# A change to a kernel

A Trainium2 kernel in raw Bass. Each change is traced through the code before it is run; then its result is given, and at the end why.

## The inputs

The reference program's inputs, by name, type and shape:

~~~text
x: float32 [4, 64, 128, 128]
L0_conv_w_embed: float32 [64, 128]
L0_conv_g1: float32 [128]
L0_conv_b1: float32 [128]
L0_conv_w_qkv: float32 [128, 384]
L0_conv_conv_w0: float32 [64, 1, 3, 3]
L0_conv_conv_b0: float32 [64]
L0_conv_conv_w1: float32 [64, 1, 3, 3]
L0_conv_conv_b1: float32 [64]
L0_conv_w_proj: float32 [128, 128]
L0_conv_b_proj: float32 [128]
L0_conv_g2: float32 [128]
L0_conv_b2: float32 [128]
L0_conv_w_fc1: float32 [128, 512]
L0_conv_b_fc1: float32 [512]
L0_conv_w_fc2: float32 [512, 128]
L0_conv_b_fc2: float32 [128]
L0_conv_w_out: float32 [128, 64]
L0_ffn_router_w: float32 [128, 8]
L0_ffn_router_b: float32 [8]
L0_ffn_expert_w: float32 [8, 128, 128]
L0_ffn_expert_b: float32 [8, 128]
~~~

## The kernel

This version passes the check below. Parts that the changes do not touch are left out, as marked.

~~~python
from contextlib import ExitStack
import concourse.bass as bass
from concourse import mybir
F32 = mybir.dt.float32
FP16 = mybir.dt.float16
ALU = mybir.AluOpType
ACT = mybir.ActivationFunctionType
AX = mybir.AxisListType
P = 128
B, C0, H, W = 4, 64, 128, 128
C = 2 * C0
NBR = 2
HB = C // 2
NH = 4
D = HB // NH
SS = 4
# ... lines 17 to 19 left out
KC = WT // P
FF = 4 * C
NF = FF // P
E = 8
E_ACT = 4
U = NH * KC
CATQ = 4
PAIRS = 4 * D
MAXROW = 96
MAXUNIT = 1024.0
# ... lines 30 to 36 stand in the diff
        self.q = k % CATQ
        self.w = 4 * it + (k - NW * self.branch)
        self.g = b * (NBR * NW) + 4 * it + k
        before = [b * NW + (self.w if self.branch == br else NW * self.branch) for br in range(NBR)]
        self.conv_free = (2 * DMA * before[0], DMA * before[1])
        self._quads = b * (NBR * NW // 4) + it
        self._k = k
    def fills(self, back):
        return self._quads + (self._k - back) // 4 + 1
# ... lines 46 to 58 left out
def lookahead(eng, n, u, body):
    stages(eng, n, u, 2, lambda steps: body(*steps))
class Slot:
    def __init__(self, b, it, s, loop):
        def stage(ahead):
            c = s + ahead
            n = NBR * NW
            inside = loop or 0 <= c < n
            window = Window(b, it, c) if inside else None
            count = window.g if inside else b * n + min(max(c, 0), n)
            return window, count
# ... lines 70 to 75 stand in the diff
def pipeline(eng, b, body):
    for s in range(-3, 1):
        body(Slot(b, 0, s, False))
    with eng.Fori(0, 7) as it:
        for k in range(1, 5):
            body(Slot(b, it, k, True))
# ... lines 82 to 88 left out
def build(nc, x, w_embed, g1, b1, w_qkv, conv_w0, conv_b0, conv_w1, conv_b1, w_proj, b_proj, g2, b2,
# ... lines 90 to 96 left out
    with ExitStack() as ctx:
        def sb(name, shape, dt=F32):
            return ctx.enter_context(nc.sbuf_tensor(name, shape, dt))
        def sem(name):
            return ctx.enter_context(nc.semaphore(name))
        imgT = sb("imgT", [P, TOK])
        att0 = sb("att0", [P, TOK])
        work = sb("work", [P, 12288])
        vaug = sb("vaug", [P, 4, KC, NH, 32])
        parts = sb("parts", [P, 2, 2, WT], FP16)
        o_sb = sb("o_sb", [P, WT])
# ... lines 108 to 114 stand in the diff
        ident = sb("ident", [P, P])
        wemb = sb("wemb", [P, 2, C])
        wpr = sb("wpr", [P, NBR, C])
        wprc = sb("wprc", [P, C])
        wout = sb("wout", [P, P])
        cw = sb("cw", [P, NBR, 9])
        cb = sb("cb", [P, NBR])
        cols = sb("cols", [P, 10 + NF])
        mx = sb("mx", [P, 2, 32])
        mxh = sb("mxh", [P, U], FP16)
        mxb = sb("mxb", [2 * U, P], FP16)
        rec = sb("rec", [P, KC, NH])
        rec_wide = sb("rec_wide", [P, WT])
        stat = sb("stat", [P, 2, 8, 6])
        mv = sb("mv", [P, 2, 8, 2])
        lnr = sb("lnr", [P, 2, 4, 8])
        konst = sb("konst", [P, 6, 8])
        G1, B1, G2, B2, BP, BF2 = (cols[:, i:i + 1] for i in range(6))
        BF1 = [cols[:, 10 + i:11 + i] for i in range(NF)]
        EPS6, EPS5, NHALF, NEG1 = (konst[:, i, :] for i in range(4))
        RANK = konst[:, 5, :]
        workb = work[:, :].bitcast(FP16)
# ... lines 137 to 144 stand in the diff
        cxo = work[C0:P, 4096:5120].rearrange("p (q n) -> p q n", q=2)
        c_hT = work[:, 5120:7168].rearrange("p (q n) -> p q n", q=4)
        c_nh, c_mT, c_hfin = work[:, 7168:7680], work[:, 7680:8192], work[:, 8192:8704]
        fc1 = work[:, 8704:9216]
        fc2 = work[:, 9216:9728].rearrange("p (f n) -> p f n", f=NF)
        c_g = work[:, 9728:11776].rearrange("p (f n) -> p f n", f=NF)
# ... lines 151 to 163 left out
        bank = [ps[:, i, :] for i in range(8)]
        SM, ST, O, X0, X1, X2 = bank[0:2], bank[2:4], bank[4], bank[5], bank[6], bank[7]
        EA, TB = bank[0:4], bank[4:6]
        CH, CT1, CT2, CF, CM, CY = bank[0], bank[1], bank[2], bank[3:5], bank[5], bank[6]
        DT, DL, DB, DY = bank[0:2], bank[2][:, 0:E * G8], bank[3], [ps[:, 4:6, :], ps[:, 6:8, :]]
# ... lines 169 to 185 stand in the diff
        a_e, a_tr = sem("a_embedded"), sem("a_turned")
        c_h, c_t1, c_t2 = sem("c_h"), sem("c_turned"), sem("c_turned_back")
        c_f1, c_f2, c_y = sem("c_fc1"), sem("c_fc2"), sem("c_y")
        d_tr, d_lg, d_gt = sem("d_turned"), sem("d_logits"), sem("d_gates_turned")
        d_bm, d_y = sem("d_bias_made"), sem("d_experts")
# ... lines 191 to 197 left out
        s_vte, s_vke, s_mxe = sem("vT_stored"), sem("v_by_key_stored"), sem("max_stored")
# ... lines 199 to 207 left out
        s_red, s_mh, s_mxs = sem("tile_max"), sem("max_high"), sem("max_split")
        s_lo, s_rec, s_att = sem("low_part"), sem("recip_done"), sem("att_stored")
        s_rw = sem("recip_widened")
        n_bn, n_mv, a_bn, a_mv = sem("n_stats"), sem("n_moments"), sem("a_stats"), sem("a_moments")
# ... lines 212 to 220 left out
        s_id, s_kset = sem("identity_set"), sem("fixed_rows_set")
        s_cv, s_cvc = sem("conv_done"), sem("conv_step")
        n_ln, n_rs, a_ln, a_rs = sem("n_ln_step"), sem("n_rstd"), sem("a_ln_step"), sem("a_rstd")
# ... lines 224 to 229 left out
        ENGINES = 5
        def settle(eng):
            eng.sem_inc(s_settled, 1)
        def phase_end(eng, n):
            settle(eng)
            eng.drain().then_inc(s_phase, 1)
            eng.wait_ge(s_phase, ENGINES * n)
            settle(eng)
        n_weights = 38
        def start_up(eng, owns):
            for start, sems in owns.items():
                for s in sems:
                    eng.sem_inc(s, start)
        def qk_view(win):
            if win.branch == 0:
                return imgT[:, :].rearrange("p (h m c) -> p h m c", m=NW, c=SS)[:, :, win.w, :]
            return imgT[:, bass.ds(win.w * WT, WT)].rearrange("p (y a c) -> p a y c", y=SS, a=2)
        def half_view(win, a):
            if win.branch == 0:
                return imgT[:, :].rearrange("p (h m c) -> p h m c", m=NW, c=SS)[:, 63 * a:63 * a + 65, win.w, :]
            return imgT[:, bass.ds(win.w * WT, WT)].rearrange("p (y c) -> p y c", y=SS)[:, :, 63 * a:63 * a + 65]
        def vt_psum(win, a):
            lo = 1 - a
            if win.branch == 0:
                return X1[:, 0:264].rearrange("p (y c) -> p y c", c=SS)[:, lo:lo + 65, :]
            return X1[:, 0:264].rearrange("p (y c) -> p y c", y=SS)[:, :, lo:lo + 65]
# ... lines 256 to 258 left out
        def _(sp):
            start_up(sp, SP_OWNS)
            def load(dst, src):
                sp.dma_start(dst, src).then_inc(s_w, DMA)
            sp.wait_ge(s_set, 1)
            for h in range(2):
                load(wemb[C0 * h:C0 * h + C0, h, :], w_embed)
            load(wout[:, C0:P], w_out)
            load(wprc[:, :], w_proj)
            for br in range(NBR):
                load(wqk[:, br, 0:HB], w_qkv[:, HB * br:HB * br + HB])
                load(wqk[:, br, HB:P], w_qkv[:, C + HB * br:C + HB * br + HB])
                for a in range(2):
                    load(wv[:, br, a, HB * a:HB * a + HB], w_qkv[:, 2 * C + HB * br:2 * C + HB * br + HB])
                    load(cw[HB * a:HB * a + HB, br, :],
                         (conv_w0, conv_w1)[br].rearrange("c o y s -> c (o y s)"))
                    load(cb[HB * a:HB * a + HB, br:br + 1], (conv_b0, conv_b1)[br].rearrange("(c o) -> c o", o=1))
                for j in range(NH):
                    load(wpr[32 * j:32 * j + D, br, :], w_proj[HB * br + D * j:HB * br + D * j + D, :])
            for i, v in enumerate((g1, b1, g2, b2, b_proj, b_fc2)):
                load(cols[:, i:i + 1], v.rearrange("(c o) -> c o", o=1))
            for f in range(NF):
                load(cols[:, 10 + f:11 + f], b_fc1[P * f:P * f + P].rearrange("(c o) -> c o", o=1))
            def n_load(s, q):
                sp.dma_start(rows_in[:, q], x_rows[bass.ds(s * G8, G8)].rearrange("c h m -> h c m")) \
                    .then_inc(n_ld[q], DMA)
            def n_store(s, q):
                sp.wait_ge(n_nm, s + 3)
# ... lines 287 to 302 stand in the diff
                with sp.Fori(0, NW // 8) as it:
                    for q in range(4):
                        for h in range(2):
                            i = it * 8 + 2 * q + h
                            if h == 0:
                                sp.wait_ge(a_e, b * NW + i + 2)
                                settle(sp)
                            sp.dma_start(xa[C0 * h:C0 * h + C0, q, :],
                                         xn_d[bass.ds(b * C0, C0), bass.ds(i * SS, SS), :]
# ... lines 312 to 322 stand in the diff
                        settle(sp)
                    for j in range(NH):
                        if t.P:
                            for side, cat in ((0, qcat), (1, kcat)):
                                for half in range(2):
                                    s = parts[HB * side + D * j:HB * side + D * j + D, t.P.q % 2, :, :]
# ... lines 329 to 335 stand in the diff
                            if t.L.branch == 0:
                                for a in range(2):
                                    sp.dma_start(conv0_d[b, 16 * a:16 * a + 16, :, bass.ds(t.L.w * 16, 16)]
                                                 .rearrange("i c x -> c i x"),
                                                 cv_out[HB * a:HB * a + HB, :].rearrange("p (i x) -> p i x", x=16)) \
                                        .then_inc(s_cvd0, DMA)
                            else:
                                sp.dma_start(conv1_d[b, t.L.w].rearrange("a c n -> (a c) n"), cv_out[:, :]) \
                                    .then_inc(s_cvd1, DMA)
                pipeline(sp, b, slot)
                sp.wait_ge(s_cvd0, (b + 1) * (NW * 2 * DMA) + DMA)
                settle(sp)
                sp.wait_ge(s_cvd1, (b + 1) * (NW * DMA) + DMA)
# ... lines 349 to 352 left out
                def c_load(i, q):
# ... lines 354 to 356 left out
                    sp.dma_start(cx[0:HB, 1, q, :], conv0_d[b, i]).then_inc(c_ld[q], DMA)
                    sp.dma_start(cx[HB:P, 1, q, :].rearrange("p (a n) -> p a n", a=2),
                                 conv1_d[b, i].rearrange("a c n -> c a n")).then_inc(c_ld[q], DMA)
                def c_store(i, q):
                    sp.wait_ge(c_xo, b * NW + i + 2)
                    settle(sp)
                    sp.dma_start(x2_d[bass.ds(b * C0, C0), bass.ds(i * SS, SS), :].rearrange("c y m -> c (y m)"),
                                 cxo[:, q % 2, :]).then_inc(c_st[q % 2], DMA)
# ... lines 365 to 372 left out
                for q in range(2):
                    sp.wait_ge(c_st[q], (b + 1) * (DMA * NW // 2) + DMA)
# ... lines 375 to 379 left out
            def d_store(s, q):
                sp.wait_ge(d_out, G8 // 2 * (s + 1) + 3)
                settle(sp)
                sp.dma_start(out_rows[bass.ds(s * G8, G8)].rearrange("c h w -> h c w"), d_acc[:, q]) \
                    .then_inc(d_st[q], DMA)
# ... lines 385 to 388 left out
            for t in range(G8):
                sp.dma_start(d_eb[E * t:E * t + E, t, :], expert_b).then_inc(d_w, DMA)
# ... lines 391 to 394 left out
            with sp.Fori(0, STEPS // 2 - 1) as it:
                for q in range(2):
                    sp.wait_ge(d_bi, 2 * (it * 2 + q) + 3)
# ... lines 398 to 402 left out
            for q in range(2):
                sp.wait_ge(d_st[q], DMA * (STEPS // 2 + 1))
                settle(sp)
        @block.tensor
        def _(pe):
            start_up(pe, PE_OWNS)
            phase_end(pe, 1)
            pe.wait_ge(s_w, DMA * n_weights)
            pe.wait_ge(s_id, 2)
            pe.wait_ge(s_qs, 1)
            with pe.Fori(0, B) as b:
                def a_step(steps):
                    cur, _, new = steps
                    if new:
# ... lines 417 to 419 left out
                        for t in range(4):
                            mm = pe.matmul(EA[new.k % 4][:, P * t:P * t + P], xa[:, new.k // 2, P * t:P * t + P],
                                           wemb[:, new.k % 2, :], start=True, stop=True)
                        mm.then_inc(a_e, 1)
                    if cur:
                        n = b * NW + cur.i
                        pe.wait_ge(a_nm, n + 5)
                        pe.wait_ge(a_ev, n + 1)
                        for t in range(4):
                            mm = pe.transpose(TB[cur.k % 2][:, P * t:P * t + P],
                                              ihat[:, cur.k % 2, P * t:P * t + P], ident[:, :])
# ... lines 431 to 441 stand in the diff
                def scores(t, u):
                    i, j = u // NH, u % NH
                    if u == 0:
                        pe.wait_ge(s_mrow, DMA * (t.nT + 2))
                    pe.wait_ge(s_exp, U * t.nT + u + 1)
                    pe.matmul(ST[u % 2], kcat[0:MAXROW + 2, t.T.q, j, P * i:P * i + P],
                          qcat[0:MAXROW + 2, t.T.q, j, :],
                              start=True, stop=True).then_inc(s_st, 1)
                def values(win, n, g):
                    if g == 0:
                        pe.wait_ge(s_vke, n + 2)
                        pe.wait_ge(s_oev, n + 1)
                    pe.wait_ge(s_exp, U * n + NH * g + NH + 2)
                    for j in range(NH):
                        mm = pe.matmul(O[32 * j:32 * j + 32, :], vaug[:, win.q, 2 * (g % 2) + g // 2, j, :],
                                       probs[:, (NH * g + j) % 8, :], start=(g == 0), stop=(g == KC - 1),
# ... lines 458 to 468 stand in the diff
                        pe.matmul(X0, wqk[:, t.P.branch, :], qk_view(t.P), start=True, stop=True) \
                            .then_inc(s_qk, 1)
                    for k in range(U):
                        if t.T:
# ... lines 473 to 478 stand in the diff
                            pe.wait_ge(s_vte, t.nP + 1)
                            pe.wait_ge(s_att, t.nF + 1)
                            for a in range(2):
                                mm = pe.matmul(vt_psum(t.P, a), wv[:, t.P.branch, a, :], half_view(t.P, a),
                                               start=(a == 0), stop=(a == 1), skip_group_check=True)
                            mm.then_inc(s_vt, 1)
                        if k % NH == 1 and k > 1 and t.T:
                            values(t.T, t.nT, k // NH - 1)
                        if k == 7 and t.F:
                            pe.wait_ge(s_oev, t.nF + 2)
                            pe.wait_ge(s_lo, t.nP + (2 if t.P else 1))
                            pe.wait_ge(s_rec, t.nF + 1)
                            for c in range(KC):
                                mm = pe.transpose(X0[:, P * c:P * c + P], o_sb[:, P * c:P * c + P], ident[:, :])
                            mm.then_inc(s_ot, 1)
                        if k == 7 and t.P:
                            pe.wait_ge(s_vte, t.nP + 2)
                            pe.wait_ge(s_mxe, t.nR + (2 if t.R else 1))
                            pe.wait_ge(s_vke, t.nP + 1)
                            for i in range(2):
                                mm = pe.transpose(X2[:, P * i:P * i + P], v_own[:, P * i:P * i + P], ident[:, :])
                            mm.then_inc(s_vk, 1)
                        if k == 11 and t.F:
                            pe.wait_ge(s_rw, t.nF + 1)
                            pe.wait_ge(s_vte, t.nP + (2 if t.P else 1))
                            pe.wait_ge(s_att, t.nF + 1)
                            for c in range(KC):
                                mm = pe.transpose(X1[:, P * c:P * c + P], rec_wide[:, P * c:P * c + P], ident[:, :])
                            mm.then_inc(s_bt, 1)
# ... lines 508 to 510 left out
                def c_step(steps):
                    Y, M, N, A = steps
# ... lines 513 to 524 left out
                    if N:
# ... lines 526 to 528 left out
                        for t in range(4):
                            mm = pe.transpose(CT2[:, P * t:P * t + P], c_nh[:, P * t:P * t + P], ident[:, :])
                        mm.then_inc(c_t2, 1)
                    if A:
# ... lines 533 to 539 left out
                        for m, (w, v) in enumerate(terms):
                            mm = pe.matmul(CH, w, v, start=(m == 0), stop=(m == 3))
                        mm.then_inc(c_h, 1)
                    def second(fs):
# ... lines 544 to 546 left out
                        for f in fs:
                            pe.wait_ge(c_gl, NF * n + f + 3)
                            mm = pe.matmul(CM, fc2[:, f, :], c_g[:, f, :], start=(f == 0), stop=(f == NF - 1))
                        if fs[-1] == NF - 1:
                            mm.then_inc(c_f2, 1)
                    if M:
                        second([0, 1])
                    if A:
# ... lines 555 to 557 left out
                        for t in range(4):
                            mm = pe.transpose(CT1[:, P * t:P * t + P], c_hT[:, A.k, P * t:P * t + P], ident[:, :])
                        mm.then_inc(c_t1, 1)
# ... lines 561 to 565 left out
            def d_step(cur, nxt):
                def turn():
                    pe.wait_ge(d_nm, nxt.i + 3)
                    pe.wait_ge(d_xt, 2 * nxt.i + 1)
                    for h in range(2):
                        for t in range(4):
                            mm = pe.transpose(DT[h][:, P * t:P * t + P], d_xl[:, 4 * h + t, :], ident[:, :])
                        mm.then_inc(d_tr, 1)
                def logits():
                    pe.wait_ge(d_xt, 2 * nxt.i + 3)
                    pe.wait_ge(d_g, nxt.i + 1)
                    for t in range(G8):
                        mm = pe.matmul(DL[:, E * t:E * t + E], d_xT[:, nxt.k, t, :], d_rw, start=True, stop=True)
                    mm.then_inc(d_lg, 1)
                def experts(ts):
                    for t in ts:
                        pe.wait_ge(d_cb, G8 * cur.i + t + 2)
                        pe.wait_ge(d_sc, G8 * cur.i + t + 2)
                        for h in range(2):
                            mm = pe.matmul(DY[t % 2][:, h, :], d_xT[:, cur.k, t, :],
                                           d_ew[:, 4 * h:4 * h + 4, :].rearrange("p e n -> p (e n)"),
                                           start=True, stop=True)
                        mm.then_inc(d_y, 1)
                if cur:
# ... lines 590 to 592 left out
                    pe.transpose(DB[0:E * G8, 0:P], d_gate[:, cur.k, :, :].rearrange("p t e -> p (t e)"),
                                 ident[:, :]).then_inc(d_gt, 1)
# ... lines 595 to 611 left out
        def _(act):
            start_up(act, ACT_OWNS)
            act.wait_ge(s_w, DMA * n_weights)
            act.mul(wqk[:, :, 0:HB], wqk[:, :, 0:HB], float(D) ** -0.5).then_inc(s_qs, 1)
            def n_step(cur, nxt):
                if cur:
                    act.wait_ge(n_rs, cur.i + 3)
# ... lines 619 to 627 stand in the diff
                    if cur:
                        act.wait_ge(a_tr, b * NW + cur.i + 3)
                        act.activation(imgT[:, bass.ds(cur.i * WT, WT)], TB[cur.k % 2], ACT.Identity,
                                       bias=B1, scale=G1).then_inc(a_ev, 1)
                lookahead(act, NW, 8, a_step)
                phase_end(act, b * 3 + 2)
                def exponentials(t, u):
                    if u % NH == 0:
                        act.wait_ge(s_pv, KC * t.nT + u // NH + 15)
# ... lines 637 to 653 stand in the diff
                            act.copy(o_sb[:, :], O).then_inc(s_oev, 1)
                        if u == 4 and t.P:
                            act.wait_ge(s_vt, t.nP + 1)
                            act.wait_ge(s_cv, t.nP + 1)
                            act.wait_ge(s_vk, t.nP + 1)
                            if t.P.branch == 0:
# ... lines 660 to 666 left out
                        if u == 9 and t.P:
                            act.wait_ge(s_vk, t.nP + 2)
                            act.wait_ge(s_pv, KC * (t.nP - 3) + 16)
                            act.copy(vaug[:, t.P.q, :, :, 0:D],
                                     X2[:, 0:KC * HB].rearrange("p (c j d) -> p c j d", c=KC, j=NH)) \
                                .then_inc(s_vke, 1)
                pipeline(act, b, slot)
                phase_end(act, b * 3 + 3)
                def c_step(steps):
                    M = steps[1]
                    if M:
                        n = b * NW + M.i
                        act.wait_ge(c_f2, n + 1)
                        for f in range(NF):
                            act.wait_ge(c_f1, NF * n + f + 2)
                            act.activation(c_g[:, f, :], CF[f % 2], ACT.Gelu, bias=BF1[f]).then_inc(c_gl, 1)
                stages(act, NW, 4, 4, c_step)
                phase_end(act, b * 3 + 4)
            def d_step(cur, nxt):
                def scale(ts):
# ... lines 687 to 694 left out
                if cur:
                    act.wait_ge(d_gt, cur.i + 3)
                    act.wait_ge(d_bm, 2 * cur.i + 1)
                    act.copy(d_gT, DB[0:E * G8, 0:P]).then_inc(d_gte, 1)
                    scale([0, 1])
                if nxt:
                    act.wait_ge(d_rs, nxt.i + 3)
                    act.wait_ge(d_tr, 2 * nxt.i + 1)
                    for t in range(G8):
                        a = act.activation(d_xl[:, t, :], d_x[:, nxt.k, t, :], ACT.Identity,
                                           bias=lnr[:, nxt.k, 3, t:t + 1], scale=lnr[:, nxt.k, 1, t:t + 1])
# ... lines 706 to 718 left out
            lookahead(act, STEPS, 2, d_step)
        @block.vector
        def _(dve):
            start_up(dve, DVE_OWNS)
            for tile in (wpr, wv, wemb, wout, vT[0], vT[1], vaug):
                shape = tile.shape
                dve.memset(tile[tuple(slice(None) for _ in shape)], 0.0).then_inc(s_dz, 1)
            dve.wait_ge(s_dz, 7)
            dve.memset(vaug[:, :, :, :, D:D + 1], 1.0)
            for i, v in enumerate((1e-6, 1e-5, -0.5, -1.0, 0.0)):
                dve.memset(konst[:, i, :], v)
            for e in range(E):
                dve.memset(konst[:, 5, e:e + 1], float(E - e))
            dve.drain().then_inc(s_set, 1)
            def moments(tiles, k, stats_sem, moments_sem, n):
                for t, tile in enumerate(tiles):
                    a = dve.bn_stats(stat[:, k, t, :], tile)
                a.then_inc(stats_sem, 1)
                dve.wait_ge(stats_sem, n + 1)
                settle(dve)
                for t in range(len(tiles)):
                    a = dve.bn_aggr(mv[:, k, t, :], stat[:, k, t, :])
                a.then_inc(moments_sem, 1)
            def n_step(cur, nxt):
# ... lines 743 to 750 stand in the diff
                    if nxt:
                        n = b * NW + nxt.i
                        dve.wait_ge(a_e, n + 9)
                        moments([EA[nxt.k % 4][:, P * t:P * t + P] for t in range(4)], nxt.k % 2, a_bn, a_mv, n)
                    if cur:
                        n = b * NW + cur.i
                        q = cur.k % 2
                        dve.wait_ge(a_rs, n + 1)
                        dve.wait_ge(a_tr, n + 1)
                        for t in range(4):
                            a = dve.tensor_scalar(ihat[:, q, P * t:P * t + P], EA[cur.k % 4][:, P * t:P * t + P],
                                                  lnr[:, q, 1, t:t + 1], lnr[:, q, 3, t:t + 1], ALU.mult, ALU.add)
# ... lines 763 to 768 stand in the diff
                    j, i = k // KC, k % KC
                    dve.wait_ge(s_sm, U * t.nM + k + 1)
                    dve.tensor_reduce(mx[:, t.M.q % 2, k:k + 1], SM[k % 2], AX.X, ALU.max, negate=True) \
                        .then_inc(s_red, 1)
                def slot(t):
# ... lines 774 to 780 stand in the diff
                        if k == 8 and t.F:
                            dve.wait_ge(s_ot, t.nF + 1)
                            dve.wait_ge(s_bt, t.nF + 1)
                            dve.reciprocal(rec[:, :, :],
                                           X0.rearrange("p (c j x) -> p c j x", c=KC, j=NH)[:, :, :, D]) \
                                .then_inc(s_rec, 1)
                            dve.wait_ge(s_rec, t.nF + 2)
                            dve.tensor_copy(rec_wide[:, :].rearrange("p (c j x) -> p (c j) x", c=KC, j=NH),
                                            rec[:, :, :].rearrange("p c j -> p (c j)").unsqueeze(2)
                                            .broadcast_to([P, KC * NH, 32])).then_inc(s_rw, 1)
# ... lines 791 to 798 left out
                    if t.M:
                        m = mx[:, t.M.q % 2, :]
                        dve.wait_ge(s_red, U * (t.nM + 2) + U + 2)
                        dve.tensor_scalar(mxh[:, :], m[:, 0:U], 1 / MAXUNIT, None, ALU.mult).then_inc(s_mh, 1)
                        dve.wait_ge(s_mh, t.nM + 1)
                        dve.scalar_tensor_tensor(out=m[:, U:2 * U], in0=mxh[:, :], scalar=-MAXUNIT, in1=m[:, 0:U],
                                                 op0=ALU.mult, op1=ALU.add).then_inc(s_mxs, 1)
                pipeline(dve, b, slot)
                phase_end(dve, b * 3 + 3)
                def c_step(steps):
                    Y, M, N, A = steps
# ... lines 810 to 819 left out
                    if Y:
# ... lines 821 to 823 left out
                        dve.wait_ge(c_st[q], DMA * (b * (NW // 2) + 2 * Y.fill - 1 + Y.k // 2))
                        dve.tensor_tensor(by_column(cxo[:, q, :]),
                                          CY[C0:P, :].rearrange("p (m y c) -> p m y c", m=NW, y=SS),
                                          by_column(cx[C0:P, 0, Y.k, :]), ALU.add).then_inc(c_xo, 1)
                    if N:
# ... lines 829 to 831 left out
                        dve.tensor_scalar(c_mT, CT2, G2, B2, ALU.mult, ALU.add).then_inc(c_m, 1)
                    if A:
                        n = b * NW + A.i
                        dve.wait_ge(c_h, n + 1)
                        dve.tensor_scalar(c_hT[:, A.k, :], CH, BP, None, ALU.add).then_inc(c_hs, 1)
                        dve.wait_ge(c_t1, n + 1)
                        moments([CT1[:, P * t:P * t + P] for t in range(4)], A.k % 2, c_bn, c_mv, n)
                    if M:
                        n = b * NW + M.i
                        dve.wait_ge(c_f2, n + 2)
                        dve.scalar_tensor_tensor(out=c_hfin, in0=CM, scalar=BF2, in1=c_hT[:, M.k, :],
                                                 op0=ALU.add, op1=ALU.add).then_inc(c_hf, 1)
# ... lines 844 to 851 left out
            GSTEP = 17
            def gating(j):
                base = GSTEP * j.i
# ... lines 855 to 858 left out
                dve.wait_ge(d_gs, base + 1)
                dve.tensor_reduce(m1, lg, AX.X, ALU.max).then_inc(d_gs, 1)
                dve.wait_ge(d_gs, base + 2)
                dve.tensor_tensor(pick, lg, spread(m1), ALU.is_ge).then_inc(d_gs, 1)
                dve.wait_ge(d_gs, base + 3)
                dve.tensor_tensor(pick, pick, over_tiles(RANK), ALU.mult).then_inc(d_gs, 1)
                dve.wait_ge(d_gs, base + 4)
                dve.tensor_reduce(top, pick, AX.X, ALU.max).then_inc(d_gs, 1)
                dve.wait_ge(d_gs, base + 5)
                dve.tensor_tensor(oh1, pick, spread(top), ALU.is_equal).then_inc(d_gs, 1)
                dve.wait_ge(d_gs, base + 6)
                dve.scalar_tensor_tensor(out=lg2, in0=oh1, scalar=-1e38, in1=lg, op0=ALU.mult, op1=ALU.add) \
                    .then_inc(d_gs, 1)
                dve.wait_ge(d_gs, base + 7)
                dve.tensor_reduce(m2, lg2, AX.X, ALU.max).then_inc(d_gs, 1)
                dve.wait_ge(d_gs, base + 8)
# ... lines 875 to 877 left out
                dve.wait_ge(d_gs, base + 9)
                dve.tensor_tensor(pick, pick, over_tiles(RANK), ALU.mult).then_inc(d_gs, 1)
                dve.wait_ge(d_gs, base + 10)
                dve.tensor_reduce(top, pick, AX.X, ALU.max).then_inc(d_gs, 1)
                dve.wait_ge(d_gs, base + 11)
                dve.tensor_tensor(oh2, pick, spread(top), ALU.is_equal).then_inc(d_gs, 1)
                dve.wait_ge(d_gs, base + 12)
                dve.wait_ge(d_e2, j.i + 2)
                dve.tensor_scalar(d_s[:, 5, :], d_s[:, 1, :], 1.0, None, ALU.add).then_inc(d_gs, 1)
                dve.wait_ge(d_gs, base + 13)
                dve.reciprocal(d_s[:, 6, :], d_s[:, 5, :]).then_inc(d_gs, 1)
                dve.wait_ge(d_gs, base + 14)
                dve.tensor_tensor(d_s[:, 7, :], d_s[:, 6, :], d_s[:, 1, :], ALU.mult).then_inc(d_gs, 1)
                dve.wait_ge(d_gs, base + 15)
                dve.tensor_tensor(oh1, oh1, spread(d_s[:, 6, :]), ALU.mult).then_inc(d_gs, 1)
                dve.wait_ge(d_gs, base + 16)
                dve.tensor_tensor(oh2, oh2, spread(d_s[:, 7, :]), ALU.mult).then_inc(d_gs, 1)
                dve.wait_ge(d_gs, base + GSTEP)
                dve.wait_ge(d_gt, j.i + 1)
                dve.tensor_tensor(d_gate[:, j.k, :, :], oh1, oh2, ALU.add).then_inc(d_g, 1)
            def d_step(cur, nxt):
# ... lines 899 to 902 left out
                if cur:
                    for t in range(G8):
                        if t in (1, 2):
                            h = t - 1
                            dve.wait_ge(d_st[cur.k], DMA * cur.fill)
                            dve.wait_ge(d_bm, 2 * cur.i + h + 2)
                            dve.tensor_tensor(d_acc[:, cur.k, 4 * h:4 * h + 4, :].rearrange("p t n -> p (t n)"), DB,
                                              d_x[:, cur.k, 4 * h:4 * h + 4, :].rearrange("p t n -> p (t n)"),
                                              ALU.add).then_inc(d_bi, 1)
# ... lines 912 to 914 left out
                        for m in range(half):
                            for z in range(2):
# ... lines 917 to 919 left out
                                if m == 0:
                                    ins = dve.tensor_scalar(s, y, g, None, ALU.mult)
                                else:
                                    dve.wait_ge(d_ac, (half - 1) * 2 * (G8 * cur.i + t) + 2 * (m - 1) + z + 1)
                                    ins = dve.scalar_tensor_tensor(out=s, in0=y, scalar=g, in1=s,
                                                                   op0=ALU.mult, op1=ALU.add)
                                if m < half - 1:
                                    ins.then_inc(d_ac, 1)
                        ins.then_inc(d_cb, 1)
# ... lines 929 to 933 left out
        def _(pool):
            start_up(pool, POOL_OWNS)
            pool.memset(ident[:, :], 0.0).then_inc(s_id, 1)
# ... lines 937 to 940 left out
            def ln_small(m, to, n, eps, step, steps_before, done):
                pool.tensor_tensor(to[:, 0, 0:n], m[:, 0:n, 1], eps[:, 0:n], ALU.add).then_inc(step, 1)
                pool.wait_ge(step, steps_before + 1)
                pool.tensor_tensor(to[:, 1, 0:n], to[:, 0, 0:n], NHALF[:, 0:n], ALU.pow).then_inc(step, 1)
                pool.wait_ge(step, steps_before + 2)
                pool.tensor_tensor(to[:, 2, 0:n], m[:, 0:n, 0], to[:, 1, 0:n], ALU.mult).then_inc(step, 1)
                pool.wait_ge(step, steps_before + 3)
                pool.tensor_tensor(to[:, 3, 0:n], to[:, 2, 0:n], NEG1[:, 0:n], ALU.mult).then_inc(done, 1)
            def n_step(cur, nxt):
# ... lines 950 to 957 stand in the diff
                    if nxt:
                        n = b * NW + nxt.i
                        pool.wait_ge(a_mv, n + 1)
                        pool.wait_ge(a_nm, n + 3)
# ... lines 962 to 968 stand in the diff
                def slot(t):
                    if not t.P:
                        return
                    br = t.P.branch
                    pool.wait_ge(s_vte, t.nP + 2)
                    shape = dict(y=64) if br == 0 else dict(y=SS)
                    def grid(v):
                        return v.rearrange("p (y c) -> p y c", **shape)
                    def tap(n):
                        y, c = n // 3, n % 3
                        return vT[0][:, y:y + 64, c:c + 4] if br == 0 else vT[1][:, y:y + 4, c:c + 64]
                    base = CVS * t.nP
                    pool.wait_ge(s_cv, t.nP + 1)
                    settle(pool)
# ... lines 983 to 1002 stand in the diff
                pipeline(pool, b, slot)
                phase_end(pool, b * 3 + 3)
                def c_step(steps):
                    A = steps[3]
# ... lines 1007 to 1014 left out
            def d_step(cur, nxt):
                def total(pairs):
                    for h in pairs:
# ... lines 1018 to 1023 left out
                        pool.tensor_tensor(v[0], v[0], v[1], ALU.add).then_inc(d_sum, 1)
                        pool.tensor_tensor(v[2], v[2], v[3], ALU.add).then_inc(d_sum, 1)
                        pool.tensor_tensor(v[4], v[4], v[5], ALU.add).then_inc(d_sum, 1)
                        pool.wait_ge(d_sum, SUMS * n + 2)
                        pool.tensor_tensor(v[0], v[0], v[2], ALU.add).then_inc(d_sum, 1)
                        pool.wait_ge(d_sum, SUMS * n + 3)
                        pool.tensor_tensor(acc, acc, v[4], ALU.add).then_inc(d_ps, 1)
                        pool.wait_ge(d_sum, SUMS * n + 4)
                        pool.wait_ge(d_ps, n + 1)
                        pool.tensor_tensor(acc, acc, v[0], ALU.add).then_inc(d_out, 1)
# ... lines 1034 to 1058 left out
~~~

## The check

Each version is built for the chip and then run in the instruction-level simulator with its race detector on. The run must end, and the outputs must be finite and agree with the reference within bounds. A version can fail by a data race, a semaphore race, a deadlock, NaN or inf, wrong values, a read of memory that it has not written, or a refusal by the build. The simulator fills memory that was never written with NaN and refuses most reads of bytes that still belong to an earlier tile.

## Change 1, to the kernel above

~~~diff
--- before.py
+++ after.py
@@ -30,7 +30,7 @@
 G8 = 8
 STEPS = B * C0 // G8
 DMA = 16
-CAT_DMAS = 4 * NH
+CAT_DMAS = 4 * NH // 2
 class Window:
     def __init__(self, b, it, k):
         self.branch = 1 if k >= NW else 0
@@ -70,6 +70,7 @@
         self.P, self.nP = stage(3)
         self.L, self.nL = stage(2)
         self.M, self.nM = stage(2)
+        self.first_M = not loop and s == -2
         self.R, self.nR = stage(1)
         self.T, self.nT = stage(0)
         self.F, self.nF = stage(-1)
@@ -108,7 +109,7 @@
         vT = [sb("vT0", [P, 66, 6]), sb("vT1", [P, 6, 66])]
         v_own = sb("v_own", [P, 256])
         cv_acc = sb("cv_acc", [P, 256])
-        cv_tmp = sb("cv_tmp", [P, 256])
+        cv_tmp = [sb(f"cv_tmp{i}", [P, 256]) for i in range(2)]
         cv_out = sb("cv_out", [P, 256])
         wqk = sb("wqk", [P, NBR, P])
         wv = sb("wv", [P, NBR, 2, P])
@@ -137,8 +138,8 @@
         qcat = workb[:, 0:8192].rearrange("p (q j n) -> p q j n", q=CATQ, j=NH)
         kcat = workb[:, 8192:16384].rearrange("p (q j n) -> p q j n", q=CATQ, j=NH)
         probs = work[:, 8192:12288].rearrange("p (u n) -> p u n", u=8)
-        rows_in = work[:, 0:2048].rearrange("p (q t m) -> p q t m", q=2, t=G8)
-        rows_out = work[:, 2048:4096].rearrange("p (q t m) -> p q t m", q=2, t=G8)
+        rows_in = work[:, 0:4096].rearrange("p (q t m) -> p q t m", q=4, t=G8)
+        rows_out = work[:, 4096:8192].rearrange("p (q t m) -> p q t m", q=4, t=G8)
         xa = work[:, 0:2048].rearrange("p (q n) -> p q n", q=4)
         ihat = work[:, 2048:3072].rearrange("p (q n) -> p q n", q=2)
         cx = work[:, 0:4096].rearrange("p (t q n) -> p t q n", t=2, q=4)
@@ -169,17 +170,17 @@
         s_settled = sem("settled")
         s_phase = sem("phase")
         s_w, s_fc, d_w = sem("weights"), sem("mlp_weights"), sem("expert_weights")
-        n_ld = [sem(f"n_load{i}") for i in range(2)]
-        n_st = [sem(f"n_written{i}") for i in range(2)]
+        n_ld = [sem(f"n_load{i}") for i in range(4)]
+        n_st = [sem(f"n_written{i}") for i in range(4)]
         a_ld = [sem(f"a_load{i}") for i in range(4)]
-        s_cat = [sem(f"cat_filled{i}") for i in range(CATQ)]
+        s_cat = [[sem(f"cat_heads{2 * h}_{i}") for i in range(CATQ)] for h in range(2)]
         s_mrow = sem("max_rows_filled")
         s_cvd0, s_cvd1 = sem("conv0_written"), sem("conv1_written")
         c_ld = [sem(f"c_load{i}") for i in range(4)]
         c_st = [sem(f"c_written{i}") for i in range(2)]
         d_ld = [sem(f"d_load{i}") for i in range(2)]
         d_st = [sem(f"d_written{i}") for i in range(2)]
-        SP_OWNS = {DMA: n_st + s_cat + [s_mrow, s_cvd0, s_cvd1] + c_st + d_st}
+        SP_OWNS = {DMA: n_st + s_cat[0] + s_cat[1] + [s_mrow, s_cvd0, s_cvd1] + c_st + d_st}
         s_qk, s_vt, s_vk = sem("qk_made"), sem("vT_made"), sem("v_by_key_made")
         s_mxt, s_sm, s_st = sem("max_turned"), sem("max_scores"), sem("scores")
         s_pv, s_ot, s_bt = sem("values_summed"), sem("out_turned"), sem("recip_spread")
@@ -287,16 +288,16 @@
                 settle(sp)
                 sp.dma_start(xn_d[bass.ds(s * G8, G8)].rearrange("c h m -> h c m"), rows_out[:, q]) \
                     .then_inc(n_st[q], DMA)
-            for q in range(2):
+            for q in range(4):
                 n_load(q, q)
-            with sp.Fori(0, STEPS // 2 - 1) as it:
-                for q in range(2):
-                    n_store(it * 2 + q, q)
-                    n_load(it * 2 + q + 2, q)
-            for q in range(2):
-                n_store(STEPS - 2 + q, q)
-            for q in range(2):
-                sp.wait_ge(n_st[q], DMA * (STEPS // 2 + 1))
+            with sp.Fori(0, STEPS // 4 - 1) as it:
+                for q in range(4):
+                    n_store(it * 4 + q, q)
+                    n_load(it * 4 + q + 4, q)
+            for q in range(4):
+                n_store(STEPS - 4 + q, q)
+            for q in range(4):
+                sp.wait_ge(n_st[q], DMA * (STEPS // 4 + 1))
                 settle(sp)
             phase_end(sp, 1)
             with sp.Fori(0, B) as b:
@@ -312,11 +313,6 @@
                                          .rearrange("c y m -> c (y m)")).then_inc(a_ld[q], DMA)
                 phase_end(sp, b * 3 + 2)
                 def slot(t):
-                    if t.R:
-                        sp.wait_ge(s_mxe, t.nR + 2)
-                        settle(sp)
-                        sp.dma_start(qcat[MAXROW:MAXROW + 2, t.R.q].rearrange("p j n -> p (j n)"), mxb[:, :]) \
-                            .then_inc(s_mrow, DMA)
                     if t.P:
                         sp.wait_ge(s_lo, t.nP + 2)
                         sp.wait_ge(s_st, U * (t.nP - 3) + 64)
@@ -329,7 +325,12 @@
                                     rows = bass.AP(tensor=s.tensor, offset=s.offset + (0 if side else WT * half),
                                                    ap=[[s.ap[0][0], D], [WT if side else 0, 2], [1, WT]])
                                     sp.dma_start(cat[2 * D * half:2 * D * half + 2 * D, t.P.q, j, :], rows) \
-                                        .then_inc(s_cat[t.P.q], DMA)
+                                        .then_inc(s_cat[j // 2][t.P.q], DMA)
+                        if j == 0 and t.R:
+                            sp.wait_ge(s_mxe, t.nR + 2)
+                            settle(sp)
+                            sp.dma_start(qcat[MAXROW:MAXROW + 2, t.R.q].rearrange("p j n -> p (j n)"), mxb[:, :]) \
+                                .then_inc(s_mrow, DMA)
                         if j == 1 and t.L:
                             sp.wait_ge(s_cv, t.nL + 2)
                             settle(sp)
@@ -431,11 +432,12 @@
                         mm.then_inc(a_tr, 1)
                 stages(pe, NW, 8, 3, a_step)
                 phase_end(pe, b * 3 + 2)
-                pe.wait_ge(s_kset, b + 1)
                 def scores_for_max(t, k):
                     j, i = k // KC, k % KC
-                    if k == 0:
-                        pe.wait_ge(s_cat[t.M.q], DMA * CAT_DMAS * t.M.fills(0) + DMA)
+                    if k == 0 and t.first_M:
+                        pe.wait_ge(s_kset, 2 * (b + 1))
+                    if k % (U // 2) == 0:
+                        pe.wait_ge(s_cat[2 * k // U][t.M.q], DMA * CAT_DMAS * t.M.fills(0) + DMA)
                     pe.wait_ge(s_red, U * (t.nM + 2) + k + 1)
                     pe.matmul(SM[k % 2], qcat[0:MAXROW, t.M.q, j, P * i:P * i + P], kcat[0:MAXROW, t.M.q, j, :],
                               start=True, stop=True).then_inc(s_sm, 1)
@@ -458,11 +460,6 @@
                                        tile_position=(0, 32 * j), skip_group_check=True)
                     mm.then_inc(s_pv, 1)
                 def slot(t):
-                    if t.R:
-                        pe.wait_ge(s_mxs, t.nR + 1)
-                        pe.wait_ge(s_mxe, t.nR + 1)
-                        pe.wait_ge(s_vke, t.nP + 1)
-                        pe.transpose(X2[0:2 * U, 0:P], mx[:, t.R.q % 2, :], ident[:, :]).then_inc(s_mxt, 1)
                     if t.P:
                         pe.wait_ge(s_lo, t.nP + 1)
                         pe.wait_ge(s_rec, t.nF + 1)
@@ -473,6 +470,11 @@
                             scores(t, k)
                         if t.M:
                             scores_for_max(t, k)
+                        if k == 1 and t.R:
+                            pe.wait_ge(s_mxs, t.nR + 1)
+                            pe.wait_ge(s_mxe, t.nR + 1)
+                            pe.wait_ge(s_vke, t.nP + 1)
+                            pe.transpose(X2[0:2 * U, 0:P], mx[:, t.R.q % 2, :], ident[:, :]).then_inc(s_mxt, 1)
                         if k == 1 and t.F:
                             values(t.F, t.nF, KC - 1)
                         if k == 3 and t.P:
@@ -619,9 +621,9 @@
                     act.wait_ge(n_st[cur.k], DMA * cur.fill)
                     for t in range(G8):
                         a = act.activation(rows_out[:, cur.k, t, :], rows_in[:, cur.k, t, :], ACT.Identity,
-                                           bias=lnr[:, cur.k, 3, t:t + 1], scale=lnr[:, cur.k, 1, t:t + 1])
+                                           bias=lnr[:, cur.k % 2, 3, t:t + 1], scale=lnr[:, cur.k % 2, 1, t:t + 1])
                     a.then_inc(n_nm, 1)
-            lookahead(act, STEPS, 2, n_step)
+            lookahead(act, STEPS, 4, n_step)
             phase_end(act, 1)
             with act.Fori(0, B) as b:
                 def a_step(cur, nxt):
@@ -637,17 +639,18 @@
                     act.wait_ge(s_st, U * t.nT + u + 65)
                     act.activation(probs[:, u % 8, :], ST[u % 2], ACT.Exp).then_inc(s_exp, 1)
                 def slot(t):
-                    if t.R:
-                        act.wait_ge(s_mxt, t.nR + 3)
-                        act.wait_ge(s_mrow, DMA * (t.nR + 1))
-                        act.mul(mxb[:, :], X2[0:2 * U, 0:P], 1 / MAXUNIT).then_inc(s_mxe, 1)
                     if t.P:
                         act.wait_ge(s_qk, t.nP + 1)
-                        act.wait_ge(s_cat[(t.P.q + 2) % CATQ], DMA * CAT_DMAS * t.P.fills(2) + DMA)
+                        for h in range(2):
+                            act.wait_ge(s_cat[h][(t.P.q + 2) % CATQ], DMA * CAT_DMAS * t.P.fills(2) + DMA)
                         act.copy(parts[:, t.P.q % 2, 0, :], X0).then_inc(s_hb, 1)
                     for u in range(U):
                         if t.T:
                             exponentials(t, u)
+                        if u == 1 and t.R:
+                            act.wait_ge(s_mxt, t.nR + 3)
+                            act.wait_ge(s_mrow, DMA * (t.nR + 1))
+                            act.mul(mxb[:, :], X2[0:2 * U, 0:P], 1 / MAXUNIT).then_inc(s_mxe, 1)
                         if u == 1 and t.F:
                             act.wait_ge(s_pv, KC * t.nF + KC + 16)
                             act.wait_ge(s_att, t.nF + 1)
@@ -743,8 +746,8 @@
                 if nxt:
                     dve.wait_ge(n_ld[nxt.k], DMA * nxt.fill)
                     dve.wait_ge(n_rs, nxt.i + 1)
-                    moments([rows_in[:, nxt.k, t, :] for t in range(G8)], nxt.k, n_bn, n_mv, nxt.i)
-            lookahead(dve, STEPS, 2, n_step)
+                    moments([rows_in[:, nxt.k, t, :] for t in range(G8)], nxt.k % 2, n_bn, n_mv, nxt.i)
+            lookahead(dve, STEPS, 4, n_step)
             phase_end(dve, 1)
             with dve.Fori(0, B) as b:
                 def a_step(cur, nxt):
@@ -763,6 +766,7 @@
                         a.then_inc(a_nm, 1)
                 lookahead(dve, NW, 4, a_step)
                 phase_end(dve, b * 3 + 2)
+                dve.memset(workb[PAIRS:MAXROW, 4096:16384], 0.0).then_inc(s_kset, 1)
                 def tile_max(t, k):
                     if k == 0:
                         dve.wait_ge(s_mxt, t.nM + 1)
@@ -774,7 +778,7 @@
                     for k in range(U):
                         if t.M:
                             tile_max(t, k)
-                        if k == 1 and t.P:
+                        if k == 0 and t.P:
                             dve.wait_ge(s_hb, t.nP + 1)
                             dve.tensor_tensor(parts[:, t.P.q % 2, 1, :], X0, parts[:, t.P.q % 2, 0, :],
                                               ALU.subtract).then_inc(s_lo, 1)
@@ -950,8 +954,8 @@
                 if nxt:
                     pool.wait_ge(n_mv, nxt.i + 1)
                     pool.wait_ge(n_nm, nxt.i + 1)
-                    ln_small(mv[:, nxt.k], lnr[:, nxt.k], G8, EPS6, n_ln, 3 * nxt.i, n_rs)
-            lookahead(pool, STEPS, 2, n_step)
+                    ln_small(mv[:, nxt.k % 2], lnr[:, nxt.k % 2], G8, EPS6, n_ln, 3 * nxt.i, n_rs)
+            lookahead(pool, STEPS, 4, n_step)
             phase_end(pool, 1)
             with pool.Fori(0, B) as b:
                 def a_step(cur, nxt):
@@ -962,7 +966,7 @@
                         ln_small(mv[:, nxt.k % 2], lnr[:, nxt.k % 2], 4, EPS5, a_ln, 3 * n, a_rs)
                 lookahead(pool, NW, 4, a_step)
                 phase_end(pool, b * 3 + 2)
-                pool.memset(workb[PAIRS:MAXROW, 0:16384], 0.0)
+                pool.memset(workb[PAIRS:MAXROW, 0:4096], 0.0)
                 pool.memset(kcat[MAXROW:MAXROW + 2, :, :, :].rearrange("p q j n -> p (q j n)"), MAXUNIT)
                 pool.drain().then_inc(s_kset, 1)
                 CVS = 16
@@ -983,20 +987,20 @@
                     pool.tensor_scalar(grid(cv_acc[:, :]), tap(0), cw[:, br, 0:1], cb[:, br:br + 1],
                                        ALU.mult, ALU.add).then_inc(s_cvc, 1)
                     for n in range(1, 9):
-                        pool.tensor_scalar(grid(cv_tmp[:, :]), tap(n), cw[:, br, n:n + 1], 0.0,
+                        pool.tensor_scalar(grid(cv_tmp[n % 2][:, :]), tap(n), cw[:, br, n:n + 1], 0.0,
                                            ALU.mult, ALU.add).then_inc(s_cvc, 1)
-                        pool.wait_ge(s_cvc, base + 2 * n)
-                        if n < 8:
-                            pool.tensor_tensor(cv_acc[:, :], cv_acc[:, :], cv_tmp[:, :], ALU.add) \
+                        if n > 1:
+                            pool.wait_ge(s_cvc, base + 2 * n - 2)
+                            pool.tensor_tensor(cv_acc[:, :], cv_acc[:, :], cv_tmp[(n - 1) % 2][:, :], ALU.add) \
                                 .then_inc(s_cvc, 1)
-                            pool.wait_ge(s_cvc, base + 2 * n + 1)
                             settle(pool)
+                    pool.wait_ge(s_cvc, base + CVS)
                     pool.wait_ge(s_cvd0, t.P.conv_free[0] + DMA)
                     pool.wait_ge(s_cvd1, t.P.conv_free[1] + DMA)
                     if br == 0:
-                        ins = pool.tensor_tensor(cv_out[:, :], cv_acc[:, :], cv_tmp[:, :], ALU.add)
+                        ins = pool.tensor_tensor(cv_out[:, :], cv_acc[:, :], cv_tmp[0][:, :], ALU.add)
                     else:
-                        v = [z[:, :].rearrange("p (y m c) -> p y m c", y=SS, m=16) for z in (cv_acc, cv_tmp)]
+                        v = [z[:, :].rearrange("p (y m c) -> p y m c", y=SS, m=16) for z in (cv_acc, cv_tmp[0])]
                         ins = pool.tensor_tensor(cv_out[:, :].rearrange("p (m y c) -> p y m c", y=SS, m=16),
                                                  v[0], v[1], ALU.add)
                     ins.then_inc(s_cv, 1)
~~~

### Trace

1. The diff, hunk by hunk.
   - `CAT_DMAS` goes from 16 to 8.
   - `Slot.first_M` is new.
   - `cv_tmp` becomes two [P, 256] float32 tensors.
   - `rows_in` and `rows_out` become four deep, over `work` 0:4096 and 4096:8192.
   - `n_ld` and `n_st` grow to four, and `s_cat` to 2 x 4.
   - The SP row loops step by four.
   - The max-row DMA moves behind `j == 0`.
   - PE: the `s_kset` wait moves, `s_cat` is waited per half, and the R transpose moves to `k == 1`.
   - ACT: the `mxb` write moves to `u == 1`; the n phase uses `k % 2` for `lnr`.
   - DVE: a memset of part of `workb` is added, and the low part moves to `k == 0`.
   - Pool: a smaller memset, and the convolution is pipelined over two temporaries.

2. Row phase. STEPS is 4*64/8 = 32. Loads: 4 + 7*4 = 32, with the last index 6*4+3+4 = 31. Stores: 28 + 4.
   - Each `n_st[q]` starts at 16 and gains 8*16, so `DMA * (STEPS // 4 + 1)` = 144 is met exactly.
   - A load into slot q follows `n_store`, whose `n_nm >= s + 3` says that ACT has read that slot.
   - `lnr`, `mv` and `stat` stay two deep. Pool waits `n_nm >= nxt.i + 1`; since SP's s + 3 means s is done, the start is 2 and step i-2 has been consumed. DVE's `n_rs >= nxt.i + 1` gives the same for `mv`.
   - The definition of `fill` is left out. The row views end at 8192 of 12288.

3. `s_cat` counts. Per half: 2 heads x 2 sides x 2 copies = 8 DMAs, which is `CAT_DMAS`. U = 16, so `2 * k // U` is 0 at k = 0 and 1 at k = 8, and j = k // 4 reads heads 2 and 3 from k = 8. ACT waits for both halves of P-2 before it overwrites `parts`. This closes.

4. Zero rows. D = 16, so PAIRS = 64. Pool writes rows 64:96 at columns 0:4096, DVE the same rows at 4096:16384, Pool rows 96:98 of `kcat`. These are disjoint from each other and from SP's rows 0:64.
   - Does PE read before both are done? `first_M` is true at s = -2, where M is window 0, and the wait is `2 * (b + 1)`. Each image adds one from DVE and one from Pool's drain, so neither alone meets it. Later reads are behind it on PE.

5. Moved max row: can it lock up? A middle slot has windows P = 10, M = 9, R = 8, T = 7.
   - PE k = 0 needs `s_mrow` for 7, sent in SP's previous slot, and `s_cat` half 0 for 9, also previous.
   - ACT copies X0 after the fills of 8, DVE does `tile_max(0)` and then the low part, and SP goes on.
   - PE at k = 1 needs `s_mxs` for 8 (end of DVE's previous slot) and `s_vke` for 9 (ACT's previous slot). ACT at u = 1 then writes `mxb`, and SP sends it after j = 0.
   - No event needs a later one of its own slot. `mxb` reuse is held by `s_mrow >= DMA * (nR + 1)`, and X2 by the unchanged `s_mxe` and `s_vke` waits.
   - The last trips lack P, but the j loop and the u loop still run, so R is served.

6. DVE's subtraction at `k == 0` still waits `s_hb`; PE rewrites X0 at k = 7 only after `s_lo >= nP + 2`. No bank conflict comes from the move.

7. Convolution. Increment order: tap0 = 1, tap1 = 2, tap2 = 3, add1 = 4, tap3 = 5, add2 = 6, through tap8 = 15, add7 = 16.
   - At n = 2 the wait is base + 2: tap0 and tap1 are done. At n = 5 it is base + 8: add3 is done and tap4 (7) too. The final wait is base + 16 = CVS, and the last add reads `cv_tmp[0]`, tap 8.
   - Does tap3 overwrite `cv_tmp[1]` while add1 reads it? No wait separates them. The Trainium skill, on the GPSIMD engine, says that core k starts the next instruction as soon as it finishes its share of the last one, on its own 16 partitions. Both operands cover the same partitions, so each core has read before it writes. The hazard named there is across cores only.

8. Space: the second `cv_tmp` adds 1024 bytes a partition. TOK = 16384, WT = 512, KC = 4, NF = 4. Bytes per partition before the change:
   - `imgT` 65536, `att0` 65536, `work` 49152: 180224.
   - `vaug` 8192, `parts` 4096, `o_sb` 2048: 194560.
   - `vT` 2 x 1584, `v_own` 1024, three convolution tiles 3072: 201824.
   - `wqk` 1024, `wv` 2048, `ident` 512, `wemb` 1024, `wpr` 1024, `wprc` 512, `wout` 512: 208480.
   - `cw` 72, `cb` 8, `cols` 56, `mx` 256, `mxh` 32, `mxb` 256 (reserved on all partitions), `rec` 64, `rec_wide` 2048, `stat` 384, `mv` 128, `lnr` 256, `konst` 192: 3752, total 212232.

9. The limit. The Trainium skill's SBUF page gives 224 KiB active, less 16 KiB of DMA descriptor scratch, about 208 KiB on trn2: 212992 bytes. Before, 760 bytes are free. After, 212232 + 1024 = 213256, which is 264 over, before any padding.
   - Does anything shrink? `rows_in` and `rows_out` are views of `work`, and `parts` and `vaug` are untouched. Nothing gives bytes back.
   - All tensors are entered in one `ExitStack`, so none is freed before `cv_tmp1` is placed.
   - Lines 151 to 163 are left out; further tensors there could only raise the sum. The page says "about", so the exact figure applied by the build is the open point.

10. Weighing. The ordering changes of steps 2 to 7 close on their own waits. The one finding is the space total: if the 16 KiB scratch is held back in full, the allocation of the second temporary cannot fit, and this would stop the kernel before any instruction runs. The riskiest access otherwise is tap3's rewrite of `cv_tmp[1]`, closed by per-core order on Pool. The forecast is a refusal by the build for lack of SBUF, with a pass as the alternative if the scratch is not charged in full.

Verdict before the run: the build refuses it (chance of passing: 38 in 100).

### Result

The version was refused by the build.

~~~text
AssertionError: ran out of SBUF while allocating tensor mv (dt.float32[128, 2, 8, 2]); need 128B, have 64B (base=229280, top=229344)
  line 1060, in kernel: build(nc, *args)
  line 130, in build: mv = sb("mv", [P, 2, 8, 2])
  line 100, in sb: return ctx.enter_context(nc.sbuf_tensor(name, shape, dt))
~~~

## Trying a fix

Step 9 found it: the second `cv_tmp` overfills SBUF. The message's `mv` needs 128 bytes and has 64; with `lnr` 256 and `konst` 192 still to come, 512 are missing. Letting `cv_tmp[1]` share `cv_out` returns 1024, provided the `s_cvd0` and `s_cvd1` waits precede the taps.

~~~diff
--- before.py
+++ after.py
@@ -110,6 +110,6 @@
         v_own = sb("v_own", [P, 256])
         cv_acc = sb("cv_acc", [P, 256])
-        cv_tmp = [sb(f"cv_tmp{i}", [P, 256]) for i in range(2)]
         cv_out = sb("cv_out", [P, 256])
+        cv_tmp = [sb("cv_tmp", [P, 256]), cv_out]
         wqk = sb("wqk", [P, NBR, P])
         wv = sb("wv", [P, NBR, 2, P])
@@ -984,4 +984,6 @@
                     base = CVS * t.nP
                     pool.wait_ge(s_cv, t.nP + 1)
+                    pool.wait_ge(s_cvd0, t.P.conv_free[0] + DMA)
+                    pool.wait_ge(s_cvd1, t.P.conv_free[1] + DMA)
                     settle(pool)
                     pool.tensor_scalar(grid(cv_acc[:, :]), tap(0), cw[:, br, 0:1], cb[:, br:br + 1],
@@ -996,6 +998,4 @@
                             settle(pool)
                     pool.wait_ge(s_cvc, base + CVS)
-                    pool.wait_ge(s_cvd0, t.P.conv_free[0] + DMA)
-                    pool.wait_ge(s_cvd1, t.P.conv_free[1] + DMA)
                     if br == 0:
                         ins = pool.tensor_tensor(cv_out[:, :], cv_acc[:, :], cv_tmp[0][:, :], ALU.add)
~~~

Space returns to the passing total. Earlier stores finish before tap 1 enters `cv_out`; the wait for `base + CVS` covers add 7, its last read as a temporary, before the final add. SP's store of the previous window needs nothing from the current convolution, so the earlier wait should not lock up. Tap 3 still follows add 1 without a wait, and the change's moved waits have not yet been run. A pass is likely. Chance of passing: 73 in 100.

The patched version failed with a data race.

~~~text
RaceCondition: Single-core race (core 0)
WRITE(cv_out) without proper synchronization with prior op READ(cv_out) which is Pool instruction #269, but this WRITE is only synchronized with Pool instructions through #267.
Prior Instruction I-12111 :  PL TensorTensor wait:S[conv_step]>=R[Pool_tmp_12108] out=[dt.float32@cv_acc_set:[[256, 128], [1, 256]]] in=[dt.float32@cv_acc_set:[[256, 128], [1, 256]], dt.float32@cv_out_set:[[256, 128], [1, 256]]] op=AluOpType.add  update:S[conv_step]++1
[cut]
~~~

### A second try, on top of the first

The space fault is gone and the build passes; a race that the refusal hid now shows, and step 7's per-core argument did not satisfy the check. The message, cut after the prior instruction, names Pool #269, an add reading `cv_out`, here `cv_tmp[1]`. It fits add 1: tap 1 is #267, tap 2 #268, and `base + 2` covers only #267 when tap 3 rewrites the buffer. The change removed the wait after each add. Tap n must wait for add n-2, whose increment is number 2n-2, so the existing wait and its `settle` belong before the tap. That mends taps 3 to 8 in both buffers and counts every increment issued so far: n taps and n-2 adds. Tap n and add n-1 still have no wait between them.

~~~diff
--- before.py
+++ after.py
@@ -990,11 +990,12 @@
                                        ALU.mult, ALU.add).then_inc(s_cvc, 1)
                     for n in range(1, 9):
+                        if n > 1:
+                            pool.wait_ge(s_cvc, base + 2 * n - 2)
+                            settle(pool)
                         pool.tensor_scalar(grid(cv_tmp[n % 2][:, :]), tap(n), cw[:, br, n:n + 1], 0.0,
                                            ALU.mult, ALU.add).then_inc(s_cvc, 1)
                         if n > 1:
-                            pool.wait_ge(s_cvc, base + 2 * n - 2)
                             pool.tensor_tensor(cv_acc[:, :], cv_acc[:, :], cv_tmp[(n - 1) % 2][:, :], ALU.add) \
                                 .then_inc(s_cvc, 1)
-                            settle(pool)
                     pool.wait_ge(s_cvc, base + CVS)
                     if br == 0:
~~~

Before tap n the wait now covers add n-2, the last reader of its buffer, and also tap n-1 and the accumulator that add n-1 needs. Sixteen increments still meet `CVS` before the final add. No new memory is taken, and the moved wait depends only on earlier Pool work, so it cannot lock up. The remaining risk is a second race in the other moved waits, which this run may not have reached. A pass is likely. Chance of passing: 80 in 100.

The patched version passed the check.

The pass confirms that sharing `cv_out` cures the space fault and that waiting for add n-2 settles the reported race; the patched version was not run on a chip. Tap 0 now waits for the earlier `cv_out` stores, so that overlap is given up, and tap 2 waits for taps 0 and 1, which only add 1 needs. The 512 missing bytes count printed tensors only. No run tested the change's other hunks alone.

## Why change 1 failed

A tensor must end at or below the top, as the message shows; before the change one temporary less left the room. The second message fits the check's rule for the race: a rewrite by a compute instruction must be ordered by waits, directly or through a chain of them, or by an explicit drain, after the buffer's last reader, also where both run on the same engine. Before the change, the wait for `base + 2 * n + 1` after each add up to the seventh supplied that.

On a chip. The build refuses this version, so no program exists and nothing reaches a chip.

The trace in hindsight. The forecast was right, for the right cause: steps 8 and 9 decided it by adding up bytes.

Step 9 is false in "760 bytes are free": by the message and the printed tensors at most 512 were free, so the excess is at least 512, not the unpadded 264. Its limit of 212992 came from "about 208 KiB"; the printed top is 229344, 32 bytes under 224 KiB. The base at `mv` is 16600 above the 212680 bytes that step 8's list, with the second temporary, gives for the tensors before it. That fits the full 16 KiB of scratch being charged plus 216 further bytes, padding among them (inferred). The build stopped at line 130, before the left-out lines 151 to 163 that step 9 mentions.

Step 10 is false in "steps 2 to 7 close on their own waits": step 7 itself says of the rewrite of `cv_tmp[1]` that "No wait separates them". For the check, per-core order does not close it: the first try's run reported a race on that buffer, and the patched version, which waits for `base + 2 * n - 2` before each tap from n = 2, passed. No run shows whether a chip would go wrong there. Step 10 is also false in "the allocation of the second temporary cannot fit": that tensor was placed, and the message names `mv`, which comes later.

To carry over. When a change gives a buffer a second copy in a kernel whose SBUF is nearly full, add up every tensor's bytes per partition, and separate new tensors from views of existing ones. If the unpadded sum already exceeds the usable size, padding and unseen tensors can only make it worse. Then check that each rewrite of either copy by a compute instruction is ordered by waits, directly or through a chain of them, or by an explicit drain, after that copy's last reader, on the same engine too.
